# A change to a kernel

A Trainium2 kernel in raw Bass. Each change is traced through the code before it is run; then its result is given, and at the end why.

## The inputs

The reference program's inputs, by name, type and shape:

~~~text
L0_attn_a_x: float32 [8, 512, 256]
L0_attn_a_Wq: float32 [256, 1024]
L0_attn_a_Wk: float32 [256, 2048]
L0_attn_a_Wv: float32 [256, 2048]
L0_attn_a_Wb: float32 [256, 16]
L0_attn_a_Wa: float32 [256, 8]
L0_attn_a_A_log: float32 [8]
L0_attn_a_dt_bias: float32 [8]
L0_attn_a_conv_q_w: float32 [1024, 1, 4]
L0_attn_a_conv_k_w: float32 [2048, 1, 4]
L0_attn_a_conv_v_w: float32 [2048, 1, 4]
L0_attn_a_Wg: float32 [256, 1024]
L0_attn_a_norm_w: float32 [128]
L0_attn_a_Wo: float32 [1024, 256]
L0_attn_b_Wq: float32 [256, 2048]
L0_attn_b_Wk: float32 [256, 512]
L0_attn_b_Wv: float32 [256, 512]
L0_attn_b_Wg: float32 [2048, 4]
L0_attn_b_Wd: float32 [512, 4]
L0_attn_b_Wo: float32 [2048, 256]
L0_ffn_W1: float32 [512, 256]
L0_ffn_b1: float32 [512]
L0_ffn_W2: float32 [512, 512]
L0_ffn_b2: float32 [512]
L0_ffn_W3: float32 [256, 512]
L0_ffn_b3: float32 [256]
~~~

## The kernel

This version passes the check below. Parts that the changes do not touch are left out, as marked.

~~~python
from contextlib import ExitStack
import numpy as np
import concourse.bass as bass
from concourse import mybir
ACT = mybir.ActivationFunctionType
ALU = mybir.AluOpType
F32 = mybir.dt.float32
F32R = mybir.dt.float32r
AX_X = mybir.AxisListType.X
P = 128
B, L, D = 8, 512, 256
KD = D // P
TT = L // P
H = 8
NJ = 2
C = 64
NC = L // C
# ... lines 18 to 23 left out
HKV, G = 4, 4
UNREACHED = 1.0e28
# ... lines 26 to 28 left out
CONSTS = {}
# ... lines 30 to 37 left out
def constants():
    m = np.zeros((P, NCONST), np.float32)
    def put(name, a):
        lo, hi = CONSTS[name]
# ... lines 42 to 64 left out
    tails = (tile[:, None] > tile[None, :TT - 1]).astype(np.float32)
    put("tails", np.tile(tails.reshape(1, -1), (P, 1)))
# ... lines 67 to 82 left out
def build_tables(nc, io, sems):
    BH = B * H
    with ExitStack() as ctx:
        def sb(name, shape, dtype=F32):
            return ctx.enter_context(nc.sbuf_tensor(name, shape, dtype))
# ... lines 88 to 90 left out
        cc = {k: const[:, lo:hi] for k, (lo, hi) in CONSTS.items()}
# ... lines 92 to 94 left out
        xn = sb("t_xn", [P, TT, D])
        stats = sb("t_stats", [P, TT, 6])
        mv = sb("t_mv", [P, TT, 2])
# ... lines 98 to 111 left out
        x_hi, x_lo = ([sb(f"t_x_{n}{i}", [P, KD, L], F32R) for i in (0, 1)] for n in ("hi", "lo"))
# ... lines 113 to 117 left out
        wh_hi, wh_lo = ([sb(f"t_wh_{n}{i}", [P, KD * NB, P], F32R) for i in (0, 1)] for n in ("hi", "lo"))
# ... lines 119 to 185 left out
                nc.gpsimd.tensor_tensor(wh_hi[par][:], wh[par][:], cc["ones"].unsqueeze(1).to_broadcast([P, KD * NB, P]), ALU.mult).then_inc(s["t_split"], 1)
# ... lines 187 to 203 left out
                            mm = nc.tensor.transpose(ps_x[:, k, m * P:(m + 1) * P], xn[:, m, k * P:(k + 1) * P], cc["ident"])
# ... lines 205 to 217 left out
            nc.tensor.matmul(ps_tab[:, 2, 0:n], cc["ones"][0:C], gf, start=True, stop=True)
# ... lines 219 to 306 left out
NB = 6
def delta_rule(nc, io, sems):
    with ExitStack() as ctx:
        def sb(name, shape, dtype=F32):
            return ctx.enter_context(nc.sbuf_tensor(name, shape, dtype))
# ... lines 312 to 316 left out
        QN = 4
        const = sb("g_const", [P, NCONST])
        cc = {k: const[:, lo:hi] for k, (lo, hi) in CONSTS.items()}
        levels = cc["levels"].rearrange("p (l n) -> p l n", l=len(LEVELS))
        norm_w = sb("g_norm_w", [P, 1])
        x_hi, x_lo = (sb(f"g_x_{i}", [P, KD, L], F32R) for i in ("hi", "lo"))
        w_hi, w_lo = (some(2, f"g_w_{i}", [P, KD, NB, P], F32R) for i in ("hi", "lo"))
# ... lines 324 to 327 left out
        kT = some(QN, "g_kT", [P, L, NJ])
        vT = sb("g_vT", [P, L, NJ])
        qT = sb("g_qT", [P, L])
# ... lines 331 to 346 left out
        at = some(2, "g_at", [P, NC, P])
# ... lines 348 to 355 left out
        oT = sb("g_oT", [P, L])
# ... lines 357 to 460 left out
        def _(pe):
            M = nc.tensor
            ident = cc["ident"]
# ... lines 464 to 530 left out
            def turn(u, q, pair, b, hp, own=True, inverse=True):
# ... lines 532 to 550 left out
                if own:
                    M.matmul(gam_b[:], rep[:, 0, :], gsum[:, 0], start=True, stop=True).then_inc(s["d_dm"], 1)
# ... lines 553 to 665 left out
        def _(act):
            A = nc.scalar.activation
            def silu(u, q, n):
# ... lines 669 to 672 left out
                A(dst, conv[TURN[n] % 2][:], ACT.Silu).then_inc(s["d_silu"], 1)
            def first_tap(u, par, n):
                act.wait_ge(s["d_silu"], 5 * u + TURN[n] + 1)
                act.wait_ge(s["d_proj"], NB * u + 1 + TURN[n] + 1)
                A(conv[TURN[n] % 2][:], BANK[n][:], ACT.Copy, scale=taps[par][:, n, CONV - 1:CONV]).then_inc(s["d_tap"], 1)
            def copy_u(u, c):
                act.wait_ge(s["d_u"], NC * u + c + 1)
                A(us[:], chn[:, 1, :], ACT.Copy).then_inc(s["d_us"], 1)
            def copy_T(u, li, hf):
                act.wait_ge(s["d_T"], NT2 * u + 2 * li + hf + 1)
                if li == NLV - 2:
                    A(half(T, hf)[0:C, :, 0:C], lev[hf][0:C, :, 0:C], ACT.Copy).then_inc(s["d_Tc"], 1)
                else:
                    A(blk(half(T, hf), LEVELS[li], 0), blk(lev[hf][:], LEVELS[li], 0), ACT.Copy).then_inc(s["d_Tc"], 1)
# ... lines 687 to 691 left out
            def turn(u, q, pair=None, b=None, hp=None, own=True, inverse=True):
                par = q % 2
                if own:
# ... lines 695 to 698 left out
                    A(dm[:].rearrange("p c n -> p (c n)"), dm_b[:], ACT.Exp).then_inc(s["d_exp"], 1)
                copy_u(u, 0)
                if own:
                    act.wait_ge(s["d_dm"], 3 * u + 2)
                    A(dmt[:].rearrange("p c n -> p (c n)"), dmt_b[:], ACT.Exp).then_inc(s["d_exp"], 1)
# ... lines 704 to 706 left out
                    A(gam[:], gam_b[:].rearrange("p c n -> p (c n)"), ACT.Exp).then_inc(s["d_exp"], 1)
# ... lines 708 to 723 left out
                if own:
# ... lines 725 to 727 left out
                    A(gate[q][:], BANK[GB][:], ACT.Silu).then_inc(s["d_gate"], 1)
# ... lines 729 to 736 left out
                if own:
                    act.wait_ge(s["d_rk2"], u + 1)
                    A(rk[:], rk2[:], ACT.Sqrt).then_inc(s["d_rk"], 1)
                act.wait_ge(s["d_o"], u + 3)
                A(osq[:], ob[:], ACT.Square).then_inc(s["d_osq"], 1)
# ... lines 742 to 745 left out
                A(osd[:], oden[:], ACT.Sqrt).then_inc(s["d_osd"], 1)
# ... lines 747 to 756 left out
        def _(dve):
# ... lines 758 to 760 left out
            LAST = 2
# ... lines 762 to 780 left out
            def lev_add(u, o, li, hf):
# ... lines 782 to 785 left out
                V.tensor_tensor(dst[0:rows], dst[0:rows], packed(lev[hf][:, :, 0:C], l)[0:rows], ALU.add).then_inc(s["d_U"], 1)
            def chain_R(u, q, c):
                dve.wait_ge(s["d_ks"], (NC - 1) * u + c)
                V.scalar_tensor_tensor(out=R[:], in0=chn[:, 0, :], scalar=ctab[(q + 2) % QN][:, 0, c:c + 1], in1=bv[q % 2][:, c, :],
                                       op0=ALU.mult, op1=ALU.add).then_inc(s["d_R"], 1)
# ... lines 791 to 798 left out
            def lower(u, par, hf):
# ... lines 800 to 802 left out
                V.tensor_tensor(half(Lm[par], hf).rearrange("p c (t j) -> p c t j", j=NJ), gram_b[hf][:].rearrange("p c (t j) -> p c t j", j=NJ),
                                half(dm, hf).unsqueeze(3).to_broadcast([P, HC, C, NJ]), ALU.mult).then_inc(s["d_L"], 1)
# ... lines 805 to 807 left out
            def turn(u, q, pair=None, b=None, hp=None, own=True, inverse=True, base=None):
# ... lines 809 to 875 left out
                V.scalar_tensor_tensor(out=oden[:], in0=oss[:], scalar=1.0 / P, in1=qden[(q + 2) % QN][:], op0=ALU.mult, op1=ALU.add).then_inc(s["d_oden"], 1)
# ... lines 877 to 885 left out
                V.tensor_tensor(on[:], ob[:], orec[:].unsqueeze(2).to_broadcast([P, TT, P]), ALU.mult).then_inc(s["d_on"], 1)
# ... lines 887 to 889 left out
                if own:
                    dve.wait_ge(s["d_kq"], u + 1)
                    dve.wait_ge(s["d_dp"], 2 * u + 1)
                    V.tensor_tensor(own_half(at[par]), pairs(by_chunk(kq_b, C)), pairs(dmt[:]), ALU.mult).then_inc(s["d_at"], 1)
# ... lines 894 to 910 left out
            V.tensor_copy(rep[:], const[:, CONSTS["ones"][0]:CONSTS["gt_rep"][1]].rearrange("p (n k) -> p n k", n=3)).then_inc(s["d_rep"], 1)
# ... lines 912 to 915 left out
        def _(pool):
            G = nc.gpsimd
            ch = Chain(pool, s["d_sub"])
            STEPS = 2 * (SM - 2) + 2
            def sums(u, pair, par):
# ... lines 921 to 923 left out
                G.tensor_tensor(gsum[:, 1], g, cc["gt"].unsqueeze(1).to_broadcast([P, NC, C]), ALU.mult).then_inc(s["d_gm"], 1)
            def substitute(u):
# ... lines 926 to 935 left out
                G.tensor_tensor(inv[:, 1], prod[:].rearrange("p i j -> p j i"), block_of("unit"), ALU.add).then_inc(s["d_X"], 1)
            def turn(u, q, pair, b, hp):
# ... lines 938 to 941 left out
                G.tensor_tensor(dmt[:], dmt[:], cc["reach"].unsqueeze(1).to_broadcast([P, NC, C]), ALU.mult).then_inc(s["d_dp"], 1)
# ... lines 943 to 947 left out
                G.tensor_tensor(ctab[q][:, 1, :], tab[par][:, 2, :], cc["ones"][:, 0:NC], ALU.mult)
# ... lines 949 to 953 left out
                G.tensor_tensor(own_half(qg[par]), span(qT), span(gam), ALU.mult).then_inc(s["d_qg"], 1)
# ... lines 955 to 974 left out
def feed_forward(nc, io, sems, p, src, dst, delta_out):
    with ExitStack() as ctx:
        def sb(name, shape, dtype=F32):
            return ctx.enter_context(nc.sbuf_tensor(f"{p}_{name}", shape, dtype))
# ... lines 979 to 981 left out
            return tuple(sb(f"{name}_{i}", shape, F32R) for i in ("hi", "lo"))
        s = {n: sems[f"{p}_{n}"] for n in FFN_SEMS}
        ident = sb("ident", [P, P])
# ... lines 985 to 991 left out
        oT = sb("oT", [P, H, L]) if delta_out else None
# ... lines 993 to 995 left out
        xn = sb("xn", [P, TT, D])
        stats, mv, rstd, eps = sb("stats", [P, TT, 6]), sb("mv", [P, TT, 2]), sb("rstd", [P, TT]), sb("eps", [P, 1])
        mark, start = sb("mark", [P, 1]), sb("start", [P, 1])
        x_hi, x_lo = parts("xT", [P, KD, L])
# ... lines 1000 to 1020 left out
        def _(sp):
            def load(b, par):
                sp.dma_start(x[par][:], rows(io[src][bass.ds(b, 1)])).then_inc(s[f"x{par}"], 16)
            def load_heads(b):
                sp.dma_start(oT[:], io["oT_d"][bass.ds(b * H + 3, H)].rearrange("h p l -> p h l")).then_inc(s["oT"], 16)
# ... lines 1026 to 1034 left out
            sp.dma_start(ident[:], io["consts"][:, CONSTS["ident"][0]:CONSTS["ident"][1]]).then_inc(s["id"], 16)
# ... lines 1036 to 1041 left out
            if delta_out:
                sp.wait_ge(s["w_lo"], READY["wo_in"])
# ... lines 1044 to 1047 left out
            def turn(b, par, first, more):
                if more == 2:
                    sp.wait_ge(s["xb"], b + 1)
                    sp.wait_ge(s["xn"], b + 1)
# ... lines 1052 to 1061 left out
        def _(pe):
            M = nc.tensor
            def product(out, terms):
                n = 0
                for hi, lo, moving_hi, moving_lo in terms:
                    for a, c in ((hi, moving_hi), (lo, moving_hi), (hi, moving_lo)):
                        mm = M.matmul(out, a, c, start=(n == 0), stop=(n == 3 * len(terms) - 1))
                        n += 1
                return mm
            def project_out(b, first):
                pe.wait_ge(s["o_lo"], H * b + H)
                for m in range(TT):
                    if not first and m % 2 == 0:
                        pe.wait_ge(s["y"], 2 * b - 2 + m // 2)
                    at = slice(m * P, (m + 1) * P)
# ... lines 1077 to 1079 left out
            def turn_rows(b):
                pe.wait_ge(s["xn"], b + 1)
                for k in range(KD):
                    for m in range(TT):
                        mm = M.transpose(xps[k][:, m * P:(m + 1) * P], xn[:, m, k * P:(k + 1) * P], ident[:])
                    mm.then_inc(s["tr"], 1)
            def layer_one(b, first):
                pe.wait_ge(s["x_hi"], KD * b + KD)
                pe.wait_ge(s["x_lo"], KD * b + KD)
                for n in range(N1):
                    if not first:
                        pe.wait_ge(s["h2v" if n % 2 else "h2a"], 2 * b - 2 + n // 2 + 1)
                    at = slice(n * P, (n + 1) * P)
                    product(hid[n][:], [(w1[0][:, k, at], w1[1][:, k, at], x_hi[:, k, :], x_lo[:, k, :]) for k in range(KD)]).then_inc(s["l1"], 1)
            def layer_two(n):
                at = slice(n * P, (n + 1) * P)
                product(hid[n][:], [(w2[0][:, k, at], w2[1][:, k, at], h1_hi[:, k, :], h1_lo[:, k, :]) for k in range(N1)]).then_inc(s["l2"], 1)
            def layer_three(b):
# ... lines 1098 to 1100 left out
                for m in range(TT):
                    at = slice(m * P, (m + 1) * P)
# ... lines 1103 to 1105 left out
            def turn(b, par, first, more):
                if first:
                    pe.wait_ge(s["w_lo"], READY["w1_in"])
                layer_one(b, first)
                if first:
                    pe.wait_ge(s["w_lo"], READY["w3_in"])
# ... lines 1112 to 1120 left out
            if delta_out:
                pe.wait_ge(s["w_lo"], READY["wo_in"])
# ... lines 1123 to 1128 left out
        def _(act):
            A = nc.scalar.activation
            def norm(b):
                act.wait_ge(s["mv"], b + 1)
                A(rstd[:], mv[:, :, 1], ACT.Sqrt, bias=eps[:]).then_inc(s["std"], 1)
            def columns(b):
                for k in range(KD):
                    act.wait_ge(s["tr"], KD * b + k + 1)
                    A(x_hi[:, k, :], xps[k][:], ACT.Copy).then_inc(s["x_hi"], 1)
            def heads(b, hs_):
                for h in hs_:
                    A(o_hi[:, h, :], oT[:, h, :], ACT.Copy).then_inc(s["o_hi"], 1)
            def relu(b, n, bias, done, free, first, sem):
# ... lines 1142 to 1144 left out
                A(hs[:, n, :], hid[n][:], ACT.Relu, bias=bias[:, n:n + 1]).then_inc(s[sem], 1)
            def high(b, n, hi, have, sem):
                act.wait_ge(s[have], 2 * b + n // 2 + 1)
                A(hi[:, n, :], hs[:, n, :], ACT.Copy).then_inc(s[sem], 1)
            def turn(b, par, first, more):
# ... lines 1150 to 1153 left out
                if split:
                    act.wait_ge(s["oT"], 16 * b + 48)
# ... lines 1156 to 1172 left out
            def split(i):
                pair, raw, name = weights[i]
                act.wait_ge(s[name], 16)
                A(flat(pair[0]), raw[:, 0:pair[0].shape[1] * pair[0].shape[2]], ACT.Copy).then_inc(s["w_hi"], 1)
            split(0)
            if delta_out:
                act.wait_ge(s["oT"], 16)
# ... lines 1180 to 1186 left out
            if delta_out:
                act.wait_ge(s["oT"], 32)
# ... lines 1189 to 1193 left out
        def _(dve):
# ... lines 1195 to 1198 left out
            def norm(b, par):
# ... lines 1200 to 1211 left out
                ins.then_inc(s["mv"], 1)
                dve.wait_ge(s["std"], b + 1)
# ... lines 1214 to 1216 left out
                V.memset(mark[:], 0.0).then_inc(s["xn"], 1)
                assert ch.n == PER
            def columns(b):
                for k in range(KD):
                    dve.wait_ge(s["x_hi"], KD * b + k + 1)
                    V.tensor_tensor(x_lo[:, k, :], xps[k][:], x_hi[:, k, :], ALU.subtract).then_inc(s["x_lo"], 1)
            def relu(b, n, bias, done, free, first, sem):
# ... lines 1224 to 1226 left out
                V.tensor_scalar(hs[:, n, :], hid[n][:], bias[:, n:n + 1], 0.0, ALU.add, ALU.max).then_inc(s[sem], 1)
            def high(b, n, hi, have, sem):
                dve.wait_ge(s[have], 2 * b + n // 2 + 1)
                V.tensor_copy(hi[:, n, :], hs[:, n, :]).then_inc(s[sem], 1)
            def result(b, par):
                dve.wait_ge(s["xb"], b + 1)
                for i in (0, 1):
                    dve.wait_ge(s["l3"], 2 * b + 1 + i)
                    t = xb[par][:, 2 * i:2 * i + 2, :]
                    V.tensor_tensor(t, t, wide[i][:], ALU.add).then_inc(s["y"], 1)
# ... lines 1237 to 1250 left out
            def split(i):
                pair, raw, _ = weights[i]
                dve.wait_ge(s["w_hi"], i + 1)
                V.tensor_tensor(flat(pair[1]), raw[:, 0:pair[0].shape[1] * pair[0].shape[2]], flat(pair[0]), ALU.subtract).then_inc(s["w_lo"], 1)
# ... lines 1255 to 1266 left out
        def _(pool):
            G = nc.gpsimd
            G.memset(eps[:], LN_EPS).then_inc(s["eps"], 1)
            G.memset(start[:], 0.0).then_inc(s["y"], 1)
            def heads(b, hs_):
                for h in hs_:
                    pool.wait_ge(s["o_hi"], H * b + h + 1)
                    G.tensor_tensor(o_lo[:, h, :], oT[:, h, :], o_hi[:, h, :], ALU.subtract).then_inc(s["o_lo"], 1)
            def low(b, n, hi, lo, have, sem):
                pool.wait_ge(s[have[n % 2]], 2 * b + n // 2 + 1)
                G.tensor_tensor(lo[:, n, :], hs[:, n, :], hi[:, n, :], ALU.subtract).then_inc(s[sem], 1)
            def keep(b, par, first):
# ... lines 1279 to 1281 left out
                G.tensor_tensor(xb[par][:], x[par][:], b3[:].unsqueeze(1).to_broadcast([P, TT, D]), ALU.add).then_inc(s["xb"], 1)
# ... lines 1283 to 1309 left out
def attention(nc, io, sems, src, dst):
    with ExitStack() as ctx:
        def sb(name, shape, dtype=F32):
            return ctx.enter_context(nc.sbuf_tensor(f"a_{name}", shape, dtype))
        def ps(name, shape):
            return ctx.enter_context(nc.psum_tensor(f"a_{name}", shape, F32))
        def two(name, shape, dtype=F32):
            return [sb(f"{name}{i}", shape, dtype) for i in (0, 1)]
        s = {n: sems[f"a_{n}"] for n in ATTN_SEMS}
        const = sb("const", [P, NCONST])
        cc = {k: const[:, lo:hi] for k, (lo, hi) in CONSTS.items()}
        ident = cc["ident"]
        NQ, NK = HKV * G, HKV
        GW = G * P + P
        SCALE = float(P) ** -0.5
        TAIL = TT - 1
        LAST = B * HKV - 1
        wg, wd = sb("wg", [P, NQ, HKV]), sb("wd", [P, NK, HKV])
        gd_hi, gd_lo = (sb(f"gd_{i}", [P, KD, 2 * HKV], F32R) for i in ("hi", "lo"))
        w = sb("w", [P, KD, GW])
        w_hi, w_lo = two("w_hi", [P, KD, GW], F32R), two("w_lo", [P, KD, GW], F32R)
        wv_hi, wv_lo = (sb(f"wv_{i}", [P, KD, NK * P], F32R) for i in ("hi", "lo"))
        wo = two("wo", [P, G, D])
        xl, x, xn = sb("xl", [P, TT, D]), two("x", [P, TT, D]), sb("xn", [P, TT, D])
        stats, mv, rstd, eps = sb("stats", [P, TT, 6]), sb("mv", [P, TT, 2]), sb("rstd", [P, TT]), sb("eps", [P, 1])
        mark, spare, start = sb("mark", [P, TT]), sb("spare", [P, 1]), sb("start", [P, 1])
        x_hi, x_lo = two("x_hi", [P, KD, L], F32R), two("x_lo", [P, KD, L], F32R)
        sig, pen, brow = (sb(n, [P, TT, HKV]) for n in ("sig", "pen", "brow"))
# ... lines 1338 to 1349 stand in the diff
        tp = [ps(f"tp{i}", [P, L]) for i in range(3)]
        out = ps("out", [P, L])
        pa, pb = ps("pa", [P, L]), ps("pb", [P, L])
        width = lambda i: (i + 1) * P
        place = {0: (0, 0), 1: (1, 0), 2: (2, 0), 3: (2, 2 * P)}
        first = [0, L, 2 * L - P, 3 * L - 3 * P]
        gates = pb[:, 0:TT * 2 * HKV].rearrange("p (m n) -> p m n", m=TT)
        block = ctx.enter_context(nc.Block())
        def loop(eng, turn):
            def batch(b, bp, begin, more):
                for n in range(HKV):
                    turn(b, bp, n, b * HKV + n, begin and n == 0, more)
# ... lines 1362 to 1367 left out
        def _(sp):
# ... lines 1369 to 1375 left out
            def load_wo(n, tp_):
                sp.dma_start(wo[tp_][:], io["wo_b"][n * G * P:(n + 1) * G * P].rearrange("(g p) d -> p g d", p=P)).then_inc(s[f"wo{tp_}"], 16)
            def spread(b, bp):
                ap = io["keep_d"]
                sp.dma_start(bass.AP(tensor=ap.tensor, offset=ap.offset, ap=[[1, P], [P, HKV * TT]]), keep[:].rearrange("p n m -> p (n m)"), allow_slow_non_contiguous=True).then_inc(s["kept"], 16)
# ... lines 1381 to 1398 left out
            sp.wait_ge(s["w_lo"], 1)
            load_w(1)
            sp.wait_ge(s["keep"], 1)
            spread(0, 0)
            def turn(b, bp, n, t, begin, more):
                if more or n < 2:
                    sp.wait_ge(s["w_lo"], t + 2)
# ... lines 1406 to 1410 left out
                if n == 0 and more:
                    sp.wait_ge(s["xn"], b + 1)
# ... lines 1413 to 1416 left out
                if n == 2 and more:
# ... lines 1418 to 1420 left out
                    sp.wait_ge(s["keep"], b + 2)
# ... lines 1422 to 1424 left out
                    else:
                        sp.wait_ge(s["wv_lo"], 1)
# ... lines 1427 to 1433 left out
        def _(pe):
            M = nc.tensor
            def product(dst_, terms):
                n = 0
                for hi, lo, moving_hi, moving_lo in terms:
                    for a, c in ((hi, moving_hi), (lo, moving_hi), (hi, moving_lo)):
                        mm = M.matmul(dst_, a, c, start=(n == 0), stop=(n == 3 * len(terms) - 1))
                        n += 1
                return mm
            def columns_of(k, bank):
                for m in range(TT):
                    mm = M.transpose(bank[:, m * P:(m + 1) * P], xn[:, m, k * P:(k + 1) * P], ident)
                mm.then_inc(s["tr"], 1)
            def gate_rows(bp):
                for m in range(TT):
                    at = slice(m * P, (m + 1) * P)
                    mm = product(gates[:, m, :], [(x_hi[bp][:, k, at], x_lo[bp][:, k, at], gd_hi[:, k, :], gd_lo[:, k, :]) for k in range(KD)])
                mm.then_inc(s["gt"], 1)
            def value_rows(bp, m):
# ... lines 1453 to 1460 stand in the diff
                return product(pa[:], [(w_hi[wp][:, k, at], w_lo[wp][:, k, at], x_hi[bp][:, k, :], x_lo[bp][:, k, :]) for k in range(KD)])
            def key(t, wp, bp):
                channels(wp, bp, G).then_inc(s["k"], 1)
            def query(t, wp, bp, g):
                channels(wp, bp, g).then_inc(s["q"], 1)
            def scores(t, g, tp_, fresh=False):
                j = G * t + g
                pe.wait_ge(s["qT"], j + 1)
                if g == 0:
                    pe.wait_ge(s["kT"], t + 1)
# ... lines 1471 to 1482 stand in the diff
                    pe.wait_ge(s["ptv"], j)
                    pe.wait_ge(s["pta"], 2 * j)
                pe.wait_ge(s["nrm"], j + 1)
                for k in range(TT):
                    bank, at = place[k]
                    for i in range(k, TT):
                        mm = M.transpose(tp[bank][:, at + (i - k) * P:at + (i - k + 1) * P], pr[g % 2][:, i, k * P:(k + 1) * P], ident)
                    if k != 2:
                        mm.then_inc(s["ptr"], 1)
            def values(t, n, g, bp, fresh=False):
                j = G * t + g
                pe.wait_ge(s["pta"], 2 * j + 2)
                pe.wait_ge(s["ptv"], j + 1)
                if not fresh:
# ... lines 1497 to 1507 stand in the diff
                for j, m in enumerate((2 * half, 2 * half + 1)):
                    for g in range(G):
                        mm = M.matmul(pb[:, j * D:(j + 1) * D], oT[tp_][:, g, m * P:(m + 1) * P], wo[tp_][:, g, :], start=(g == 0), stop=(g == G - 1))
                mm.then_inc(s["y"], 1)
            def wo_count(t, n):
                return 8 * t + (0 if n % 2 == 0 else 8)
            def turn(b, bp, n, t, begin, more):
                here, there = n % 2, 1 - n % 2
                nxt = more or n < HKV - 1
# ... lines 1517 to 1519 left out
                scores(t, 1, here)
                pe.wait_ge(s["qT"], G * t + 2)
                query(t, here, bp, 2)
                turn_probs(t, 0, begin)
                if not begin:
                    values(t - 1, prev, 3, pbp)
                if n == 0:
                    pe.wait_ge(s["v"], TT * b + TT)
                elif n == 1 or not more:
                    if not (isinstance(t, int) and t == 1):
                        pe.wait_ge(s["xadd"], 2 * t - 2)
                elif n == 2:
                    pe.wait_ge(s["x_lo"], KD * b + 2 * KD)
# ... lines 1533 to 1543 stand in the diff
                    gate_rows(1 - bp)
                elif more:
                    value_rows(1 - bp, 2)
                if nxt:
                    pe.wait_ge(s["w_lo"], t + 2)
                    if n == HKV - 1:
                        pe.wait_ge(s["x_lo"], KD * b + 2 * KD)
                    pe.wait_ge(s["qT"], G * t + 3)
                    key(t + 1, there, nb)
                scores(t, 2, here)
                if nxt:
                    pe.wait_ge(s["kT"], t + 2)
                else:
# ... lines 1557 to 1564 stand in the diff
                    if n == 0 or not more:
                        pe.wait_ge(s["frow"], t + 1)
                    elif n == 1:
                        pe.wait_ge(s["x_lo"], KD * b + KD + 1)
                    elif n == 2:
                        pe.wait_ge(s["keep"], b + 2)
                    else:
                        pe.wait_ge(s["v"], TT * b + TT + 3)
                    project_out(t - 1, there, 0)
                scores(t, 3, here)
                if nxt:
                    pe.wait_ge(s["qT"], G * t + 4)
                    query(t + 1, there, nb, 0)
                turn_probs(t, 2)
                values(t, n, 1, bp)
                if not begin:
                    pe.wait_ge(s["xadd"], 2 * t - 1)
                    project_out(t - 1, there, 1)
# ... lines 1583 to 1585 left out
                if nxt:
                    scores(t + 1, 0, there)
                    pe.wait_ge(s["qT"], G * t + 5)
                    query(t + 1, there, nb, 1)
                turn_probs(t, 3)
                values(t, n, 2, bp)
                if n == 1 and more:
                    if not begin:
                        pe.wait_ge(s["xadd"], 2 * t)
                    columns_of(1, pb)
# ... lines 1596 to 1601 stand in the diff
            for k in range(KD):
                at = slice(k * P, (k + 1) * P)
                for n in range(NQ):
                    mm = M.matmul(tp[0][:, k * HKV:(k + 1) * HKV], wqT[n * 2 // NQ][:, n % (NQ // 2), at], wg[:, n, :], start=(n == 0), stop=(n == NQ - 1))
                for n in range(NK):
                    mm = M.matmul(tp[1][:, k * HKV:(k + 1) * HKV], wvT[:, n, at], wd[:, n, :], start=(n == 0), stop=(n == NK - 1))
            mm.then_inc(s["gd"], 1)
            pe.wait_ge(s["xn"], 1)
            columns_of(0, pa)
            columns_of(1, pb)
            pe.wait_ge(s["gd_lo"], 1)
            pe.wait_ge(s["x_lo"], KD)
            gate_rows(0)
            pe.wait_ge(s["w_lo"], 1)
            key(0, 0, 0)
            pe.wait_ge(s["kT"], 1)
            query(0, 0, 0, 0)
            pe.wait_ge(s["wv_lo"], 1)
            pe.wait_ge(s["keep"], 1)
# ... lines 1621 to 1624 left out
            pe.wait_ge(s["qT"], 1)
# ... lines 1626 to 1628 left out
            values(LAST, HKV - 1, 3, 1)
            pe.wait_ge(s["wo1"], 8 * B * HKV)
            pe.wait_ge(s["xadd"], 2 * LAST)
            project_out(LAST, 1, 0)
            pe.wait_ge(s["xadd"], 2 * LAST + 1)
            project_out(LAST, 1, 1)
        @block.scalar
        def _(act):
            A = nc.scalar.activation
            def norm(b):
                act.wait_ge(s["mv"], b + 1)
                A(rstd[:], mv[:, :, 1], ACT.Sqrt, bias=eps[:]).then_inc(s["std"], 1)
            def columns(b, bp, k, bank):
                act.wait_ge(s["tr"], KD * b + k + 1)
                A(x_hi[bp][:, k, :], bank[:], ACT.Copy).then_inc(s["x_hi"], 1)
            def gate(b):
                act.wait_ge(s["gc"], b + 1)
                A(sig[:], sig[:], ACT.Exp, scale=-1.0).then_inc(s["sig"], 1)
# ... lines 1647 to 1661 stand in the diff
                    A(pr[g % 2][:, i, 0:width(i)], pr[g % 2][:, i, 0:width(i)], ACT.Exp, scale=-1.0, bias=low[g % 2][:, i:i + 1],
                      accum_out=tot[g % 2][:, i:i + 1]).then_inc(s["ex"], 1)
            def evac(t, g):
                act.wait_ge(s["ptr"], 3 * G * t + 3 * g + 2)
# ... lines 1666 to 1684 stand in the diff
                if n == 2 and more:
                    gate(b + 1)
# ... lines 1687 to 1707 stand in the diff
                    value_rows(b + 1, 1 - bp, 1)
            act.wait_ge(s["init"], 1)
            split_w(0, 0)
            norm(0)
            columns(0, 0, 0, pa)
            columns(0, 0, 1, pb)
            act.wait_ge(s["wv"], 16 * NK)
            A(wv_hi[:], kb[1][:, 0:KD, :], ACT.Copy).then_inc(s["wv_hi"], 1)
# ... lines 1716 to 1726 stand in the diff
            ch = Chain(dve, s["dve"])
            pch = Chain(dve, s["pdve"])
            PER, PRO = 3 * G, 7
            def stats_of(b):
                pch.turn(b * PRO)
                dve.wait_ge(s["xl"], 16 * b + 16)
                for m in range(TT):
                    ins = V.bn_stats(stats[:, m, :], xl[:, m, :])
                pch.link(ins)
                V.memset(spare[:], 0.0)
                for m in range(TT):
                    ins = V.bn_aggr(mv[:, m, :], stats[:, m, :])
                ins.then_inc(s["mv"], 1)
            def scale_rows(b):
                pch.turn(b * PRO, 1)
                dve.wait_ge(s["std"], b + 1)
                pch.link(V.reciprocal(rstd[:], rstd[:]))
                for m in range(TT):
                    ins = V.tensor_scalar(xn[:, m, :], xl[:, m, :], mv[:, m, 0:1], rstd[:, m:m + 1], ALU.subtract, ALU.mult)
                ins.then_inc(s["xn"], 1)
            def columns(b, bp, k, bank):
                dve.wait_ge(s["x_hi"], KD * b + k + 1)
                V.tensor_tensor(x_lo[bp][:, k, :], bank[:], x_hi[bp][:, k, :], ALU.subtract).then_inc(s["x_lo"], 1)
            def gate_start(b):
                dve.wait_ge(s["gt"], b + 1)
                V.tensor_scalar(sig[:], gates[:, :, 0:HKV], -87.5, None, ALU.max).then_inc(s["gc"], 1)
            def gate_end(b):
                pch.turn(b * PRO, 2)
                dve.wait_ge(s["sig"], b + 1)
                pch.link(V.tensor_scalar(sig[:], sig[:], 1.0, None, ALU.add))
                pch.link(V.reciprocal(pen[:], sig[:]))
                pch.link(V.scalar_tensor_tensor(out=sig[:], in0=pen[:], scalar=TINY, in1=pen[:], op0=ALU.is_ge, op1=ALU.mult))
                pch.link(V.tensor_tensor(brow[:], sig[:], gates[:, :, HKV:2 * HKV], ALU.mult))
                pch.link(V.tensor_scalar(pen[:], brow[:], TINY, NEG, ALU.is_lt, ALU.mult))
                if not (isinstance(b, int) and b == 0):
                    dve.wait_ge(s["kept"], 16 * b)
# ... lines 1763 to 1770 stand in the diff
            def diagonal(t, tp_, n, bp, count):
                dve.wait_ge(s[f"kb{bp}"], count)
                ap = bias[tp_][:, :, 0:P]
# ... lines 1774 to 1781 stand in the diff
                    dve.wait_ge(s["ptr"], 3 * j - 3)
                if g == 0:
                    dve.wait_ge(s["bp"], t + 1)
                    dve.wait_ge(s["bd"], t + 1)
                for i in range(TT):
                    dve.wait_ge(s["sc"], TT * j + i + 1)
                    V.memset(mark[:, i:i + 1], 0.0)
                    V.tensor_tensor_reduce(pr[g % 2][:, i, 0:width(i)], sc[i % 2][:, 0:width(i)], bias[tp_][:, i, 0:width(i)],
# ... lines 1790 to 1800 stand in the diff
                ch.link(V.scalar_tensor_tensor(out=cnt[:], in0=low[g % 2][:], scalar=UNREACHED, in1=cc["tail_count"], op0=ALU.is_ge, op1=ALU.mult))
                ch.link(V.tensor_tensor(cnt[:], cnt[:], tot[g % 2][:], ALU.add))
                ch.link(V.reciprocal(rec[:], cnt[:]))
                for i in range(TT):
                    ins = V.tensor_scalar(pr[g % 2][:, i, 0:width(i)], pr[g % 2][:, i, 0:width(i)], rec[:, i:i + 1], None, ALU.mult)
                ins.then_inc(s["nrm"], 1)
            def evac(t, g):
                dve.wait_ge(s["ptr"], 3 * G * t + 3 * g + 1)
                V.tensor_copy(pt[g % 2][:, 0:L], tp[0][:]).then_inc(s["ptv"], 1)
            def add_out(t, bp, half):
                dve.wait_ge(s["y"], 2 * t + 1 + half)
                xi = x[bp][:, 2 * half:2 * half + 2, :]
                V.tensor_tensor(xi, xi, pb[:].rearrange("p (m d) -> p m d", m=2), ALU.add).then_inc(s["xadd"], 1)
            def turn(b, bp, n, t, begin, more):
                here, there = n % 2, 1 - n % 2
                nxt = more or n < HKV - 1
                nb = 1 - bp if n == HKV - 1 else bp
                pbp = 1 - bp if n == 0 else bp
                logits(t, 1, here, begin)
# ... lines 1820 to 1840 stand in the diff
                    if n == 1:
                        dve.wait_ge(s[f"x{bp}"], 8 * b - 8 * bp + 16)
                    add_out(t - 1, pbp, 0)
                logits(t, 3, here)
                if nxt:
# ... lines 1846 to 1851 stand in the diff
                    add_out(t - 1, pbp, 1)
                if more or n < 2:
                    split_w(t + 2, here)
                if nxt:
                    logits(t + 1, 0, there)
                    flags(t + 1)
                    query(t + 1, 1)
# ... lines 1859 to 1864 stand in the diff
                if n < HKV - 1:
# ... lines 1866 to 1871 stand in the diff
            dve.wait_ge(s["gd"], 1)
            for i in (0, 1):
                V.tensor_copy(gd_hi[:, :, i * HKV:(i + 1) * HKV], tp[i][:, 0:KD * HKV].rearrange("p (k n) -> p k n", k=KD)).then_inc(s["gd_hi"], 1)
            dve.wait_ge(s["gd_hi"], 2)
            for i in (0, 1):
                ins = V.tensor_tensor(gd_lo[:, :, i * HKV:(i + 1) * HKV], tp[i][:, 0:KD * HKV].rearrange("p (k n) -> p k n", k=KD),
                                      gd_hi[:, :, i * HKV:(i + 1) * HKV], ALU.subtract)
            ins.then_inc(s["gd_lo"], 1)
            columns(0, 0, 0, pa)
            columns(0, 0, 1, pb)
            dve.wait_ge(s["wv_hi"], 1)
            V.tensor_tensor(wv_lo[:], kb[1][:, 0:KD, :], wv_hi[:], ALU.subtract).then_inc(s["wv_lo"], 1)
# ... lines 1884 to 1889 stand in the diff
            diagonal(0, 0, 0, 0, 16)
            logits(0, 0, 0, True)
# ... lines 1892 to 1904 stand in the diff
            def spread(tp_, n, bp, count):
                pool.wait_ge(s[f"kb{bp}"], count)
# ... lines 1907 to 1915 stand in the diff
                    else:
# ... lines 1917 to 1926 stand in the diff
    (D_SEMS, delta_rule),
    ([f"f_{n}" for n in FFN_SEMS], lambda nc, io, sems: feed_forward(nc, io, sems, "f", "x", "x1_d", True)),
    ([f"a_{n}" for n in ATTN_SEMS], lambda nc, io, sems: attention(nc, io, sems, "x1_d", "x2_d")),
    ([f"h_{n}" for n in FFN_SEMS], lambda nc, io, sems: feed_forward(nc, io, sems, "h", "x2_d", "out", False)),
]
def build(nc, io):
    for names, stage in STAGES:
        with ExitStack() as ctx:
# ... lines 1935 to 1989 left out
~~~

## The check

Each version is built for the chip and then run in the instruction-level simulator with its race detector on. The run must end, and the outputs must be finite and agree with the reference within bounds. A version can fail by a data race, a semaphore race, a deadlock, NaN or inf, wrong values, a read of memory that it has not written, or a refusal by the build. The simulator fills memory that was never written with NaN and refuses most reads of bytes that still belong to an earlier tile.

## Change 1, to the kernel above

~~~diff
--- before.py
+++ after.py
@@ -1338,12 +1338,13 @@
         keep = sb("keep", [P, HKV, TT])
         kb = two("kb", [P, HKV, L])
         bias = two("bias", [P, TT, L])
-        kT, v = two("kT", [P, L]), two("v", [P, TT, NK * P])
-        vt_hi, vt_lo = (sb(f"vt_{i}", [TAIL, NK * P], F32R) for i in ("hi", "lo"))
-        qT, pr = two("qT", [P, L]), two("pr", [P, TT, L])
+        k_hi, k_lo, v = two("k_hi", [P, L], F32R), two("k_lo", [P, L], F32R), two("v", [P, TT, NK * P])
+        q_hi, q_lo, pr = two("q_hi", [P, L], F32R), two("q_lo", [P, L], F32R), two("pr", [P, TT, L])
+        vtT, tl = sb("vtT", [P, HKV, TAIL]), two("tl", [P, L])
+        fl, dg = sb("fl", [P, TAIL]), sb("dg", [P, TAIL, P], F32R)
+        one, ones = sb("one", [P, P]), sb("ones", [P, P], F32R)
         low, tot = two("low", [P, TT]), two("tot", [P, TT])
         cnt, rec = sb("cnt", [P, TT]), sb("rec", [P, TT])
-        fl, frow = sb("fl", [P, TAIL, TAIL]), sb("frow", [TAIL, TAIL * P], F32R)
         pt = two("pt", [P, L * TT - P * 6])
         oT = two("oT", [P, G, L])
         sc = [ps(f"sc{i}", [P, L]) for i in (0, 1)]
@@ -1453,8 +1454,10 @@
                 at = slice(m * P, (m + 1) * P)
                 product(pb[:], [(x_hi[bp][:, k, at], x_lo[bp][:, k, at], wv_hi[:, k, :], wv_lo[:, k, :]) for k in range(KD)]).then_inc(s["vp"], 1)
             def tail_rows(bp):
-                for m in range(1, TT):
-                    mm = M.matmul(pb[0:TAIL, :], cc["tails"][:, m * TAIL:(m + 1) * TAIL], v[bp][:, m, :], start=(m == 1), stop=(m == TT - 1))
+                for n in range(HKV):
+                    for m in range(1, TT):
+                        mm = M.matmul(pb[:, TAIL * P + n * TAIL:TAIL * P + (n + 1) * TAIL], v[bp][:, m, n * P:(n + 1) * P],
+                                      cc["tails"][:, m * TAIL:(m + 1) * TAIL], start=(m == 1), stop=(m == TT - 1))
                 mm.then_inc(s["vtp"], 1)
             def channels(wp, bp, g):
                 at = slice(g * P, (g + 1) * P)
@@ -1471,12 +1474,11 @@
                 for i in range(TT):
                     if not (fresh and i < 2):
                         pe.wait_ge(s["lg"], TT * j + i - 1)
-                    M.matmul(sc[i % 2][:, 0:width(i)], qT[g % 2][:, i * P:(i + 1) * P], kT[tp_][:, 0:width(i)], start=True, stop=True).then_inc(s["sc"], 1)
+                    at = slice(i * P, (i + 1) * P)
+                    product(sc[i % 2][:, 0:width(i)], [(q_hi[g % 2][:, at], q_lo[g % 2][:, at], k_hi[tp_][:, 0:width(i)], k_lo[tp_][:, 0:width(i)])]).then_inc(s["sc"], 1)
             def flag_rows(t):
-                pe.wait_ge(s["fl"], t + 1)
-                for i in range(TAIL):
-                    mm = M.transpose(pb[0:TAIL, i * P:(i + 1) * P], fl[:, i, :], ident)
-                mm.then_inc(s["ftr"], 1)
+                pe.wait_ge(s["dg"], t + 1)
+                M.matmul(pb[:, 0:TAIL * P], ones[:], dg[:].rearrange("p i n -> p (i n)"), start=True, stop=True).then_inc(s["ftr"], 1)
             def turn_probs(t, g, fresh=False):
                 j = G * t + g
                 if not fresh:
@@ -1497,11 +1499,8 @@
                     pe.wait_ge(s["oT"], j)
                 at = slice(n * P, (n + 1) * P)
                 for k in range(TT):
-                    M.matmul(out[:, k * P:L], v[bp][:, k, at], pt[g % 2][:, first[k]:first[k] + L - k * P], start=(k == 0), stop=False)
-                if g == 0:
-                    pe.wait_ge(s["frow"], t + 1)
-                M.matmul(out[:, 0:TAIL * P], vt_hi[:, at], frow[:], start=False, stop=False)
-                M.matmul(out[:, 0:TAIL * P], vt_lo[:, at], frow[:], start=False, stop=True).then_inc(s["pv"], 1)
+                    mm = M.matmul(out[:, k * P:L], v[bp][:, k, at], pt[g % 2][:, first[k]:first[k] + L - k * P], start=(k == 0), stop=(k == TT - 1))
+                mm.then_inc(s["pv"], 1)
             def project_out(t, tp_, half):
                 if half == 0:
                     pe.wait_ge(s["oT"], G * t + G)
@@ -1533,11 +1532,11 @@
                 else:
                     pe.wait_ge(s["v"], TT * b + TT + 2)
                 flag_rows(t)
-                if n == 0 or more:
-                    pe.wait_ge(s["frow"], t + 1)
                 if n == 0:
                     tail_rows(bp)
-                elif n == 1 and more:
+                elif more:
+                    pe.wait_ge(s["frow"], t + 1)
+                if n == 1 and more:
                     pe.wait_ge(s["xn"], b + 2)
                     columns_of(0, pb)
                 elif n == 2 and more:
@@ -1557,8 +1556,6 @@
                     pe.wait_ge(s["qT"], G * t + 3)
                 query(t, here, bp, 3)
                 turn_probs(t, 1)
-                if n == 0:
-                    pe.wait_ge(s["vt_lo"], b + 1)
                 values(t, n, 0, bp, begin)
                 if not begin:
                     pe.wait_ge(s[f"wo{there}"], wo_count(t, n))
@@ -1596,6 +1593,7 @@
                 if n == 2 and more:
                     pe.wait_ge(s["v"], TT * b + TT + 1)
                     value_rows(1 - bp, 1)
+            pe.wait_ge(s["one"], 1)
             pe.wait_ge(s["in"], 16 * 6)
             wqT = [t[:].rearrange("p m (j d) -> p (m j) d", d=D) for t in pr]
             wvT = bias[1][:, 0:2, :].rearrange("p m (j d) -> p (m j) d", d=D)
@@ -1647,15 +1645,15 @@
             def value_rows(b, bp, m):
                 act.wait_ge(s["vp"], TT * b + m + 1)
                 A(v[bp][:, m, :], pb[:], ACT.Copy).then_inc(s["v"], 1)
-            def tail_rows(b):
-                act.wait_ge(s["vtp"], b + 1)
-                A(vt_hi[:], pb[0:TAIL, :], ACT.Copy).then_inc(s["vt_hi"], 1)
             def split_w(t, wp):
                 act.wait_ge(s["w"], 16 * t + 16)
                 A(w_hi[wp][:], w[:], ACT.Copy).then_inc(s["w_hi"], 1)
             def key(t, tp_):
                 act.wait_ge(s["k"], t + 1)
-                A(kT[tp_][:], pa[:], ACT.Copy).then_inc(s["kT"], 1)
+                A(k_hi[tp_][:], pa[:], ACT.Copy).then_inc(s["k_hi"], 1)
+            def query(t, g):
+                act.wait_ge(s["q"], G * t + g + 1)
+                A(q_hi[g % 2][:], pa[:], ACT.Copy).then_inc(s["q_hi"], 1)
             def exps(t, g):
                 for i in range(TT):
                     act.wait_ge(s["lg"], G * TT * t + g * TT + i + 1)
@@ -1666,19 +1664,13 @@
                 A(pt[g % 2][:, first[1]:first[2]], tp[1][:, 0:L - P], ACT.Copy).then_inc(s["pta"], 1)
                 act.wait_ge(s["ptr"], 3 * G * t + 3 * g + 3)
                 A(pt[g % 2][:, first[2]:first[2] + 3 * P], tp[2][:, 0:3 * P], ACT.Copy).then_inc(s["pta"], 1)
-            def head_out(t, tp_, g):
-                act.wait_ge(s["pv"], G * t + g + 1)
-                A(oT[tp_][:, g, :], out[:], ACT.Copy).then_inc(s["oT"], 1)
             def turn(b, bp, n, t, begin, more):
                 here, there = n % 2, 1 - n % 2
                 nxt = more or n < HKV - 1
                 exps(t, 1)
+                query(t, 2)
                 evac(t, 0)
-                if not begin:
-                    head_out(t - 1, there, 3)
-                if n == 0:
-                    tail_rows(b)
-                elif n == 1 and more:
+                if n == 1 and more:
                     columns(b + 1, 1 - bp, 0, pb)
                 elif n == 3 and more:
                     value_rows(b + 1, 1 - bp, 2)
@@ -1687,21 +1679,22 @@
                 if nxt:
                     key(t + 1, there)
                 exps(t, 2)
+                query(t, 3)
                 evac(t, 1)
-                head_out(t, here, 0)
                 if n == 0 and more:
                     norm(b + 1)
                 exps(t, 3)
+                if nxt:
+                    query(t + 1, 0)
                 evac(t, 2)
-                head_out(t, here, 1)
                 if more or n < 2:
                     split_w(t + 2, here)
                 if n >= 2 and more:
                     value_rows(b + 1, 1 - bp, 0 if n == 2 else 3)
                 if nxt:
                     exps(t + 1, 0)
+                    query(t + 1, 1)
                 evac(t, 3)
-                head_out(t, here, 2)
                 if n == 1 and more:
                     columns(b + 1, 1 - bp, 1, pb)
                 if n == 2 and more:
@@ -1716,11 +1709,12 @@
             split_w(1, 1)
             gate(0)
             key(0, 0)
+            query(0, 0)
             for m in range(TT):
                 value_rows(0, 0, m)
+            query(0, 1)
             exps(0, 0)
             loop(act, turn)
-            head_out(LAST, 1, 3)
         @block.vector
         def _(dve):
             V = nc.vector
@@ -1763,8 +1757,8 @@
                 V.scalar_tensor_tensor(out=keep[:].rearrange("p n m -> p m n"), in0=brow[:], scalar=1.0 / SCALE, in1=pen[:], op0=ALU.mult, op1=ALU.add).then_inc(s["keep"], 1)
                 assert pch.n == PRO
             def tail_rows(b):
-                dve.wait_ge(s["vt_hi"], b + 1)
-                V.tensor_tensor(vt_lo[:], pb[0:TAIL, :], vt_hi[:], ALU.subtract).then_inc(s["vt_lo"], 1)
+                dve.wait_ge(s["vtp"], b + 1)
+                V.tensor_copy(vtT[:].rearrange("p n i -> p (n i)"), pb[:, TAIL * P:TAIL * P + HKV * TAIL]).then_inc(s["vtT"], 1)
             def split_w(t, wp):
                 dve.wait_ge(s["w_hi"], t + 1)
                 V.tensor_tensor(w_lo[wp][:], w[:], w_hi[wp][:], ALU.subtract).then_inc(s["w_lo"], 1)
@@ -1774,8 +1768,11 @@
                 dst_ = bass.AP(tensor=ap.tensor, offset=ap.offset, ap=[list(ap.ap[0]), [L + P, TT], [1, P]])
                 V.tensor_tensor(dst_, kb[bp][:, n, :].rearrange("p (m k) -> p m k", m=TT), cc["causal"].unsqueeze(1).to_broadcast([P, TT, P]), ALU.min).then_inc(s["bd"], 1)
             def query(t, g):
-                dve.wait_ge(s["q"], G * t + g + 1)
-                V.tensor_copy(qT[g % 2][:], pa[:]).then_inc(s["qT"], 1)
+                dve.wait_ge(s["q_hi"], G * t + g + 1)
+                V.tensor_tensor(q_lo[g % 2][:], pa[:], q_hi[g % 2][:], ALU.subtract).then_inc(s["qT"], 1)
+            def key(t, tp_):
+                dve.wait_ge(s["k_hi"], t + 1)
+                V.tensor_tensor(k_lo[tp_][:], pa[:], k_hi[tp_][:], ALU.subtract).then_inc(s["kT"], 1)
             def logits(t, g, tp_, fresh=False):
                 j = G * t + g
                 if not fresh:
@@ -1790,11 +1787,18 @@
                                            -SCALE, 3.0e38, ALU.add, ALU.min, low[g % 2][:, i:i + 1]).then_inc(s["lg"], 1)
             def flags(t):
                 dve.wait_ge(s["lg"], G * TT * t + TT)
-                V.tensor_scalar(fl[:].rearrange("p a c -> p (a c)")[:, 0:TAIL * TAIL:TAIL + 1], low[0][:, 0:TAIL], UNREACHED, 1.0 / L,
-                                ALU.is_ge, ALU.mult).then_inc(s["fl"], 1)
-            def flag_rows(t):
+                if not (isinstance(t, int) and t == 0):
+                    dve.wait_ge(s["dg"], t)
+                V.tensor_scalar(fl[:], low[0][:, 0:TAIL], UNREACHED, 1.0 / L, ALU.is_ge, ALU.mult).then_inc(s["fl"], 1)
+            def flag_rows(t, b, n, tp_):
                 dve.wait_ge(s["ftr"], t + 1)
-                V.tensor_copy(frow[:], pb[0:TAIL, 0:TAIL * P]).then_inc(s["frow"], 1)
+                dve.wait_ge(s["vtT"], b + 1)
+                V.tensor_tensor(tl[tp_][:, 0:TAIL * P].rearrange("p (i l) -> p i l", i=TAIL), pb[:, 0:TAIL * P].rearrange("p (i l) -> p i l", i=TAIL),
+                                vtT[:, n, :].unsqueeze(2).to_broadcast([P, TAIL, P]), ALU.mult).then_inc(s["frow"], 1)
+            def head_out(t, tp_, g):
+                dve.wait_ge(s["pv"], G * t + g + 1)
+                dve.wait_ge(s["frow"], t + 1)
+                V.tensor_tensor(oT[tp_][:, g, :], out[:], tl[tp_][:], ALU.add).then_inc(s["oT"], 1)
             def normalise(t, g):
                 ch.turn(PER * t, 3 * g)
                 dve.wait_ge(s["ex"], G * TT * t + g * TT + TT)
@@ -1820,21 +1824,25 @@
                 query(t, 2)
                 evac(t, 0)
                 normalise(t, 1)
-                flag_rows(t)
+                if not begin:
+                    head_out(t - 1, there, 3)
                 if n == 0:
                     tail_rows(b)
-                elif n == 1 and more:
+                flag_rows(t, b, n, here)
+                if n == 1 and more:
                     columns(b + 1, 1 - bp, 0, pb)
                 elif n == 2 and more:
                     gate_start(b + 1)
                 if nxt:
                     diagonal(t + 1, there, (n + 1) % HKV, nb, kb_count(b, bp, n))
+                    key(t + 1, there)
                 logits(t, 2, here)
                 if n == 2 and more:
                     gate_end(b + 1)
                 query(t, 3)
                 evac(t, 1)
                 normalise(t, 2)
+                head_out(t, here, 0)
                 if n == 0 and more:
                     stats_of(b + 1)
                 if not begin:
@@ -1846,6 +1854,7 @@
                     query(t + 1, 0)
                 evac(t, 2)
                 normalise(t, 3)
+                head_out(t, here, 1)
                 if n == 0 and more:
                     scale_rows(b + 1)
                 if not begin:
@@ -1859,6 +1868,7 @@
                 evac(t, 3)
                 if nxt:
                     normalise(t + 1, 0)
+                head_out(t, here, 2)
                 if n == 1 and more:
                     columns(b + 1, 1 - bp, 1, pb)
             def kb_count(b, bp, n):
@@ -1866,6 +1876,7 @@
                     return 8 * b - 8 * bp + 16
                 return 8 * b + 8 * bp + 16
             dve.wait_ge(s["init"], 1)
+            V.tensor_copy(ones[:], one[:]).then_inc(s["one"], 1)
             stats_of(0)
             split_w(0, 0)
             scale_rows(0)
@@ -1884,6 +1895,7 @@
             split_w(1, 1)
             gate_start(0)
             gate_end(0)
+            key(0, 0)
             query(0, 0)
             query(0, 1)
             dve.wait_ge(s["in"], 16 * 6)
@@ -1892,13 +1904,16 @@
             flags(0)
             normalise(0, 0)
             loop(dve, turn)
+            head_out(LAST, 1, 3)
             add_out(LAST, 1, 0)
             add_out(LAST, 1, 1)
         @block.gpsimd
         def _(pool):
             Gp = nc.gpsimd
             Gp.memset(eps[:], LN_EPS)
-            Gp.memset(fl[:], 0.0)
+            for t in tl:
+                Gp.memset(t[:], 0.0)
+            Gp.memset(one[:], 1.0)
             Gp.memset(start[:], 0.0).then_inc(s["init"], 1)
             pool.wait_ge(s["init"], 1)
             zero = start[:].unsqueeze(2)
@@ -1907,9 +1922,16 @@
                 for i in range(1, TT):
                     ins = Gp.tensor_tensor(bias[tp_][:, i:i + 1, 0:i * P], kb[bp][:, n:n + 1, 0:i * P], zero.to_broadcast([P, 1, i * P]), ALU.add)
                 ins.then_inc(s["bp"], 1)
+            def diagonals(t):
+                pool.wait_ge(s["fl"], t + 1)
+                if not (isinstance(t, int) and t == 0):
+                    pool.wait_ge(s["ftr"], t)
+                Gp.tensor_tensor(dg[:], cc["ident"].unsqueeze(1).to_broadcast([P, TAIL, P]), fl[:].unsqueeze(2).to_broadcast([P, TAIL, P]),
+                                 ALU.mult).then_inc(s["dg"], 1)
             def turn(b, bp, n, t, begin, more):
                 nxt = more or n < HKV - 1
                 nb = 1 - bp if n == HKV - 1 else bp
+                diagonals(t)
                 if nxt:
                     if not begin:
                         pool.wait_ge(s["lg"], G * TT * t)
@@ -1917,10 +1939,11 @@
                         pool.wait_ge(s["gd"], 1)
                     spread(1 - n % 2, (n + 1) % HKV, nb, 8 * b - 8 * bp + 16 if n < HKV - 1 else 8 * b + 8 * bp + 16)
             spread(0, 0, 0, 16)
+            pool.wait_ge(s["in"], 16 * 6)
             loop(pool, turn)
 ATTN_SEMS = ["xl", "x0", "x1", "in", "w", "wv", "wo0", "wo1", "out0", "out1", "kept", "kb0", "kb1",
-             "gd", "gd_hi", "gd_lo", "tr", "x_hi", "x_lo", "gt", "gc", "sig", "keep", "vp", "v", "vtp", "vt_hi", "vt_lo", "w_hi", "w_lo", "wv_hi", "wv_lo",
-             "mv", "std", "xn", "k", "kT", "q", "qT", "sc", "lg", "ex", "nrm", "ptr", "pta", "ptv", "pv", "oT", "fl", "ftr", "frow",
+             "gd", "gd_hi", "gd_lo", "tr", "x_hi", "x_lo", "gt", "gc", "sig", "keep", "vp", "v", "vtp", "vtT", "dg", "one", "w_hi", "w_lo", "wv_hi", "wv_lo",
+             "mv", "std", "xn", "k", "kT", "k_hi", "q_hi", "q", "qT", "sc", "lg", "ex", "nrm", "ptr", "pta", "ptv", "pv", "oT", "fl", "ftr", "frow",
              "bp", "bd", "y", "xadd", "init", "dve", "pdve"]
 STAGES = [
     (T_SEMS, build_tables),
~~~

### Trace

1. The diff, hunk by hunk.
 - Buffers: `kT`, `qT`, `vt_hi`, `vt_lo`, `frow` and the 3x3 `fl` go. `k_hi/k_lo`, `q_hi/q_lo` (F32R pairs), `vtT`, `tl` x2, `fl` [P,3], `dg`, `one` and `ones` come.
 - PE `tail_rows` writes `pb[:, 384:396]`, with v as the stationary operand.
 - PE `scores` becomes a three-term `product`. `flag_rows` becomes one matmul of `ones` and `dg` into `pb[:, 0:384]`.
 - PE `values` loses the two tail matmuls and its `frow` wait.
 - PE `turn`: the `frow` wait is skipped when n == 0, and the `vt_lo` wait goes. The prologue waits `one`.
 - ACT loses `tail_rows` and `head_out`, gains `query`, and `key` writes `k_hi`.
 - DVE gains `key`, `head_out`, the `vtT` copy and the `tl` product; `flags` waits `dg`.
 - Pool memsets `tl` and `one`, and gains `diagonals`.
 - Semaphores `vtT dg one k_hi q_hi` are added; `vt_hi vt_lo` go.

2. Space. Removed: 4096 (kT) + 4096 (qT) + 4096 (vt) + 1536 + 36 bytes. Added: 8192 + 8192 + 48 + 4096 + 12 + 1536 + 1024. Growth is about 9 KiB. The printed large tiles (w, w_hi/lo, wv, wo, x, xl, xn, x_hi/lo, kb, bias, k, v, q, pr, tl, dg, pt, oT) come to about 189952 bytes. Against roughly 208 KiB usable (212992), that leaves about 22 KB for `const` and small tiles. NCONST is not printed, so the total cannot be formed. PSUM tiles are unchanged: 2 + 3 + 1 + 2 = 8 banks.

3. Operand legality. `head_out` reads PSUM `out` and SBUF `tl`; DVE `flag_rows` reads PSUM `pb` and SBUF `vtT`; the subtractions read `pa` and one SBUF tile. The Trainium skill's PSUM page allows at most one PSUM tensor input on VectorE, and each has one. Pool touches only `dg`, `ident` and `fl`, all SBUF. Pool writing F32R is already used by `wh_hi`. F32R meets F32R in `ones` x `dg` and in `scores`; v and `tails` are both F32.

4. Values. `ones.T @ dg` gives column (i,l) = fl[l,i] on every partition; 1/512 is a power of two. `tail_rows` gives out[d,i] = sum over m > i of v, because `tails` is `tile > i`. `tl` is that sum times the flag, which replaces the old product with `frow`. Columns 384:512 of `tl` keep the Pool zeros. `out[:, k*P:L]` begins with k = 0 over all 512 columns, so every column starts by overwriting.

5. Do the four tail groups damage `pb`? Each `start` clears bits over the bank, not data, and each group finishes before the next begins. The flag columns 0:384 keep their data. When n == 0, DVE runs `tail_rows` first, with `dve.wait_ge(s["vtp"], b + 1)`, so no DVE read of the bank overlaps the PE writes. ACT's reads are covered by PE's wait on `v` at TT*b+TT.

6. The removed `frow` wait for n == 0. Can PE overwrite `pb` before DVE reads it? With t > 0, `if n == 0 or not more: pe.wait_ge(s["frow"], t + 1)` stands before `project_out`. With t = 0 that block is skipped. However `values(0,0,1)` waits `oT` at 1; that comes from `head_out(0,0)`, which waits `frow` at 1. `flag_rows(1)` comes after this, so `xadd` being skipped at t == 1 does no harm. Between tail_rows and there, the printed PE writes go to `pa`, `sc`, `tp` and `out`. Closed. For n = 1..3 with `more`, the wait stays before the next `pb` writer.

7. Bank `pa`. Query: PE incs `q`, ACT waits it, writes `q_hi`, incs `q_hi`; DVE waits that, subtracts, incs `qT`; PE waits `qT` at 4t+2, 4t+3, 4t+4, 4t+5 before its next `pa` write. Key: `k`, `k_hi`, `kT`, and PE waits `kT` t+2 before `query(t,3)`. ACT and DVE never read the bank together.

8. Reuse of `q_hi/q_lo`. ACT's write for (t,2) follows the matmul that incs `q`, issued after `scores(t,0)`; matmuls complete in program order. Likewise (t,3) follows `scores(t,1)`, (t+1,0) follows `scores(t,2)`, and (t+1,1) follows `scores(t,3)`. `k_hi[there]` was last read by `scores(t-1,3)`, before `key(t+1)`.

9. The loop `fl`, `dg`, `ftr`. Turn 0: DVE `flags(0)` makes fl 1; Pool makes dg 1; PE makes ftr 1. DVE `flags(1)` waits dg 1 before overwriting `fl`; Pool `diagonals(1)` waits fl 2 and ftr 1 before overwriting `dg`. A middle t repeats this. Does Pool's new wait hold up `spread`? `logits(0,0)` needs bp 1 from the spread before the loop. `spread` for t+1 follows `diagonals(t)`, whose `fl` was made in turn t-1. No circle.

10. Deadlock over the moved `head_out`. DVE turn t: `logits(t,1)`, `query(t,2)`, `evac(t,0)`, `normalise(t,1)`, `head_out(t-1,3)`. PE `values(t-1,3)` follows `turn_probs(t,0)`, which needs only nrm(t,0) and old evacuations, so it completes. PE then reaches flag_rows, `key(t+1)` and `scores(t,2)`. ACT does `key(t+1)` before `exps(t,2)`; DVE does it before `logits(t,2)`. `head_out(t,0)` needs `values(t,0)`, which needs oT 4t and evac(t,0), both earlier. `project_out(t-1,0)` needs oT 4t, and `add_out(t-1,0)` comes after. `head_out(t,1)` needs `values(t,1)`, with oT 4t+1 already given. At the turn's end `query(t+1,1)` on ACT follows `exps(t+1,0)`; DVE has `logits(t+1,0)` before it. `values(t,2)` then needs oT 4t+2. Last turn: `head_out(LAST,1,3)` precedes both `add_out` calls. Nothing waits backwards.

11. The prologue. ACT: key, query 0, four value rows, query 1, exps. PE: key, kT 1, query 0, wv_lo, keep 1, and later qT 1; lines 1621 to 1624 and 1626 to 1628 are left out. DVE places query 1 before `logits(0,0)`, and scores(0,0) needs `lg` from its third tile, so PE must issue query 1 ahead of finishing scores, which fits ACT's order. Whether value rows sit in 1621 to 1624 is unseen.

12. Same-engine hazards on DVE. VectorE gives no safe read after write by order alone, so the waits matter. `tl`: `head_out` waits `frow`. `vtT`: `flag_rows` waits `vtT`. Overwriting `vtT` in the next batch follows head_outs that waited `frow` of the last reader. `tl[here]`, last read by head_out(t-2,3), is followed by oT to PE, then pv back to DVE before flag_rows(t). `oT[here]` from t-2 was read by project_out(t-2,1), whose `y` DVE waited in add_out. `ones`: DVE waits `init`, PE waits `one`.

13. Weighing. No fault stands. The riskiest access is the next `pb` overwrite after turn 0's tail rows without a direct `frow` wait; it is closed by `dve.wait_ge(s["frow"], t + 1)` in `head_out` through `oT`. Remaining doubt lies in the omitted prologue lines and NCONST. The forecast is that the version passes.

Verdict before the run: it passes the check (chance of passing: 82 in 100).

### Result

The version read memory that it had not written, or went out of bounds.

~~~text
RuntimeError: Attempt to read data for sbuf tensor a_x_hi1 (id: 181) accessed memory that's potentially conflicting with
  - f_oT (line 978, 
~~~

## Trying a fix

The message says that a read of `a_x_hi1` met bytes still belonging to `f_oT`, a tile of an earlier stage; the rest is cut. So `x_hi[1]` was read before its first write. In the PE `turn`, the old chain began `if n == 0: tail_rows(bp)` and ended `elif more: value_rows(1 - bp, 2)`, which left that last arm to n == 3. The change closed the chain early and opened a new one with `if n == 1 and more:`. In batch 0, n == 0 now matches neither named arm and runs `value_rows(1, 2)`, while ACT writes `x_hi[1]` only from n == 1. The repair has to keep n == 0 out of the final arm; naming n == 3 does so and leaves the split `frow` wait alone. The split chains of ACT and DVE name every arm.

~~~diff
--- before.py
+++ after.py
@@ -1542,5 +1542,5 @@
                 elif n == 2 and more:
                     gate_rows(1 - bp)
-                elif more:
+                elif n == 3 and more:
                     value_rows(1 - bp, 2)
                 if nxt:
~~~

With n from 0 to 3, the last arm now runs only at n == 3, after the wait for `v`, and matches ACT's `n == 3 and more`. The stray product that also overwrote `pb` and raised `vp` early is gone. The patch adds no wait, buffer or count. The early stop may have hidden a later fault in the moved `head_out`, the `dg` loop or left-out prologue lines; the printed waits for these close, so passing is likely. Chance of passing: 84 in 100.

The patched version passed the check.

The pass confirms that naming n == 3 in the last arm cures the fault; the patched version was not run on a chip. It adds no wait or other order, gives up no part of the change, and leaves the two conditions of the split chain in place. "The split chains of ACT and DVE" in the cause is wrong for ACT: its chain was not split and only lost its first branch. The printed code shows no other place to mend.

## Why change 1 failed

Python's if/elif chaining, in the code, decides the case: once a chain has ended, a match in it keeps nothing out of the next one. Before the change, one chain held `if n == 0: tail_rows(bp)` and the bare `elif more`, so the first arm kept n = 0 out of the last.

A chip would be harmed (not run): the extra product overwrites all 512 columns of `pb`, unordered with DVE's reads of the tail and flag results, which the Trainium skill's PSUM page calls a collision if they coincide. It also gives `vp` a fifth increment in each batch with `more`.

The trace in hindsight. Step 6 is the false step: "Between tail_rows and there, the printed PE writes go to `pa`, `sc`, `tp` and `out`." It took the branch at n = 0 to end at `tail_rows`, as before the change, and did not evaluate the second chain, whose last arm is a full write of `pb`. Step 1 had listed this hunk only as a skipped `frow` wait.

Step 5's claim that no DVE read of the bank overlaps the PE writes falls with it, as does the verdict of step 13. The matching edits are harmless: DVE's chain is split in the same way and ACT's loses its first branch, but each of their remaining branches that are printed names its own n.

In step 2 the listed tiles sum to 188928 bytes; 189952 includes `one` and `ones`, which the list leaves out. Step 3's "Pool touches only `dg`, `ident` and `fl`" leaves out the new memsets of `tl` and `one`, which are in SBUF too, so its conclusion stands. The pass of the patched version brought no second fault to light.

To carry over. When a change splits an if/elif chain in two, evaluate the new chain for every value that a branch before the split took, above all where a later branch is a bare `elif more`. Then check that what it calls has inputs written by then, and that nothing still has to read what it overwrites.
